# A change to a kernel

A Trainium2 kernel in Tile for eight cores. Each change is traced through the code before it is run; then its result is given, and at the end why.

## The inputs

From the reference program:

~~~python
kernel_name = 'mk_decoder_postln_d1_seqx_r2_c735e5'
~~~

The reference program's inputs, by name, type and shape, before any split over the cores:

~~~text
x: bfloat16 [16, 224, 512]
ctx_1024: bfloat16 [16, 750, 512]
L0_attn_Wq: bfloat16 [32, 32]
L0_attn_Wk: bfloat16 [32, 32]
L0_attn_Wv: bfloat16 [32, 32]
L0_attn_Wu: bfloat16 [512, 512]
L0_attn_bu: bfloat16 [512]
L0_xattn_Wq: bfloat16 [512, 512]
L0_xattn_bq: bfloat16 [512]
L0_xattn_Wk: bfloat16 [512, 512]
L0_xattn_bk: bfloat16 [512]
L0_xattn_Wv: bfloat16 [512, 512]
L0_xattn_bv: bfloat16 [512]
L0_ffn_wf: bfloat16 [512, 512]
L0_ffn_uf: bfloat16 [512, 512]
L0_ffn_bf: bfloat16 [512]
L0_ffn_wi: bfloat16 [512, 512]
L0_ffn_ui: bfloat16 [512, 512]
L0_ffn_bi: bfloat16 [512]
L0_ffn_wc: bfloat16 [512, 512]
L0_ffn_uc: bfloat16 [512, 512]
L0_ffn_bc: bfloat16 [512]
L0_ffn_wo: bfloat16 [512, 512]
L0_ffn_uo: bfloat16 [512, 512]
L0_ffn_bo: bfloat16 [512]
L0_ffn_in_c: bfloat16 [512]
~~~

## The kernel

This version passes the check below.

~~~python
from contextlib import ExitStack
import concourse.bass as bass
import concourse.tile as tile
from concourse import mybir
from concourse.kernels.custom_comms.mesh import tile_mesh_alltoall_device
F32 = mybir.dt.float32
BF = mybir.dt.bfloat16
AF = mybir.ActivationFunctionType
ALU = mybir.AluOpType
AX = mybir.AxisListType
GROUPS = [list(range(8))]
NEG = -1.0e30
D = 512
B = 224
HB = 112
T2 = 750
NB = 28
def input_shard_spec():
    return {}
def kernel(tc, ins, outs):
    nc = tc.nc
    out = outs[0]
    pid = nc.partition_id()
    pe, dve, act, pool = nc.tensor, nc.vector, nc.scalar, nc.gpsimd
    with (
        tc.sbuf_pool(name="consts", bufs=1) as cp,
        tc.sbuf_pool(name="work", bufs=2) as wp,
        tc.psum_pool(name="ps_s", bufs=2) as ps_s,
        tc.psum_pool(name="ps_m", bufs=2) as ps_m,
        tc.psum_pool(name="ps_z", bufs=1) as ps_z,
    ):
        early = ExitStack()
        ep = early.enter_context(tc.sbuf_pool(name="early", bufs=1))
        x = ins["x"]
        ctx = ins["ctx_1024"]
        dma = nc.sync
        def sb(shape, name, dt=BF, **kw):
            return cp.tile(shape, dt, name=name, **kw)
        xT = [sb([128, 4, 240], f"xT{p}") for p in range(2)]
        xn = [sb([128, 2, D], f"xn{p}") for p in range(2)]
        cT = [ep.tile([128, 4, 752], BF, name=f"cT{p}") for p in range(2)]
        cn = [ep.tile([128, 6, D], BF, name=f"cn{p}") for p in range(2)]
        def load_x(p):
            row = pid + 8 * p
            dma.dma_start_transpose(
                out=xT[p][:, :, 0:B], in_=x[bass.ds(row, 1), :, :].rearrange("o b d -> (o b) d")
            )
            dma.dma_start(
                out=xn[p][0:HB], in_=x[bass.ds(row, 1), :, :].rearrange("o (h p) d -> (o p) h d", p=HB)
            )
            for h in range(2):
                dma.dma_start(out=xn[p][HB:HB + 1, h, :], in_=ins["L0_attn_bu"][:].unsqueeze(0))
        def load_ctx_t(p):
            src = ctx[bass.ds(pid + 8 * p, 1), :, :].rearrange("o b d -> (o b) d")
            dma.dma_start_transpose(out=cT[p][:, :, 0:736], in_=src[0:736, :])
            dma.dma_start_transpose(out=cT[p][:, :, 736:752], in_=src[734:750, :])
        def load_ctx_n(p):
            src = ctx[bass.ds(pid + 8 * p, 1), :, :].rearrange("o b d -> (o b) d")
            dma.dma_start(out=cn[p][:, 0:5, :], in_=src[0:640, :].rearrange("(k p) d -> p k d", p=128))
            dma.dma_start(out=cn[p][0:110, 5, :], in_=src[640:750, :])
        slot = {"L0_attn_Wu": "sA", "L0_ffn_wo": "sA", "L0_xattn_Wq": "sB", "L0_ffn_uo": "sB"}
        def load_wT(name):
            t = sb([128, 4, D], "T_" + name, tag=slot.get(name, "T_" + name))
            dma.dma_start_transpose(out=t[:], in_=ins[name][:, :])
            return t
        def load_w(name):
            t = sb([128, 4, D], "N_" + name, tag=slot.get(name, "N_" + name))
            dma.dma_start(out=t[:], in_=ins[name][:, :].rearrange("(k p) d -> p k d", p=128))
            return t
        def load_col(name):
            t = sb([128, 4], "C_" + name)
            with nc.allow_non_contiguous_dma(reason="small bias"):
                dma.dma_start(out=t[:], in_=ins[name][:].rearrange("(k p) -> p k", p=128))
            return t
        w3 = sb([32, 3, 32], "w3")
        for i, n in enumerate(("L0_attn_Wq", "L0_attn_Wk", "L0_attn_Wv")):
            nc.scalar.dma_start(out=w3[:, i, :], in_=ins[n][:, :])
        load_x(0)
        wuT = load_wT("L0_attn_Wu")
        load_ctx_t(0)
        wq = load_w("L0_xattn_Wq")
        wk = load_w("L0_xattn_Wk")
        bq = load_col("L0_xattn_bq")
        x1s = [[sb([128, D], f"x1_{p}{i}") for i in range(2)] for p in range(2)]
        for p in range(2):
            for i in range(2):
                dma.dma_start(out=x1s[p][i][HB:HB + 1, :], in_=ins["L0_xattn_bv"][:].unsqueeze(0))
        load_ctx_n(0)
        wvT = load_wT("L0_xattn_Wv")
        load_x(1)
        gW = [load_wT("L0_ffn_w" + g) for g in "fic"]
        gb = [load_col("L0_ffn_b" + g) for g in "fic"]
        inc = load_col("L0_ffn_in_c")
        load_ctx_t(1)
        gU = [load_wT("L0_ffn_u" + g) for g in "fic"]
        load_ctx_n(1)
        woT = load_wT("L0_ffn_wo")
        uoT = load_wT("L0_ffn_uo")
        bo = sb([1, D], "bo")
        dma.dma_start(out=bo[:], in_=ins["L0_ffn_bo"][:].unsqueeze(0))
        ident = sb([128, 128], "ident")
        pool.memset(ident[:], 0.0)
        pool.affine_select(out=ident[:], in_=ident[:], pattern=[[-1, 128]], base=0, channel_multiplier=1,
                           compare_op=ALU.not_equal, fill=1.0)
        id4 = sb([32, 4, 32], "id4")
        dve.memset(id4[:], 0.0)
        dve.tensor_copy(id4[:], ident[0:32, 0:32].unsqueeze(1).to_broadcast([32, 4, 32]))
        maskS = sb([HB, 4, HB], "maskS")
        dve.memset(maskS[:], 0.0)
        pool.affine_select(out=maskS[:], in_=maskS[:], pattern=[[0, 4], [-1, HB]], base=0, channel_multiplier=1,
                           compare_op=ALU.is_ge, fill=NEG)
        oh = sb([128, 4, 128], "oh")
        dve.memset(oh[:], 0.0)
        for r in range(4):
            pool.affine_select(out=oh[32 * r:32 * r + 32], in_=oh[32 * r:32 * r + 32], pattern=[[-1, 4], [0, 128]],
                               base=0, channel_multiplier=1, compare_op=ALU.not_equal, fill=1.0)
        identb = sb([128, 128], "identb")
        pool.memset(identb[:], 0.0)
        pool.affine_select(out=identb[:], in_=identb[:], pattern=[[-1, 128]], base=0, channel_multiplier=1,
                           compare_op=ALU.not_equal, fill=1.0)
        pool.affine_select(out=identb[:, 0:HB], in_=identb[:, 0:HB], pattern=[[0, HB]], base=-HB, channel_multiplier=1,
                           compare_op=ALU.not_equal, fill=1.0)
        onesr = sb([1, 128], "onesr")
        dve.memset(onesr[:], 1.0)
        mhalf = sb([128, 2], "mhalf", F32)
        dve.memset(mhalf[:], -0.5)
        xo, qT, yT, PT0, PT1, q2T, UT, nm = [], [], [], [], [], [], [], []
        for p in range(2):
            xo.append(ep.tile([HB, 2, 16, 33], BF, name=f"xo{p}"))
            dve.memset(xo[p][:, :, :, 32:33], 1.0)
            dve.memset(xT[p][:, :, B:240], 0.0)
            qT.append(sb([128, 4, 240], f"qT{p}"))
            dve.memset(qT[p][:, :, B:240], 0.0)
            PT0.append(ep.tile([HB, 16, 240], BF, name=f"PT0{p}"))
            dve.memset(PT0[p][:, :, B:240], 0.0)
            PT1.append(sb([HB, 16, 128], f"PT1{p}"))
            dve.memset(PT1[p][:, :, HB:128], 0.0)
            nm.append(sb([HB, 2, 4, 32], f"nm{p}"))
            dve.memset(nm[p][:], 0.0)
            for lst, nme in ((yT, "yT"), (q2T, "q2T"), (UT, "UT")):
                ts = []
                for i in range(2):
                    t = sb([128, 4, 128], f"{nme}{p}{i}")
                    dve.memset(t[:, :, HB:128], 0.0)
                    ts.append(t)
                lst.append(ts)
        def misc(name, dt=F32, n=512):
            return ps_m.tile([128, n], dt, name=name, tag="misc")
        def stile(name):
            return ps_s.tile([128, 2, 512], F32, name=name, tag="S")
        wqr = sb([32, 4, 32], "wqr")
        dve.tensor_copy(wqr[:], w3[:, 0, :].unsqueeze(1).to_broadcast([32, 4, 32]))
        aq = sb([128, 128], "aq")
        wv4 = sb([128, 128], "wv4")
        dve.memset(aq[:], 0.0)
        dve.memset(wv4[:], 0.0)
        pt = misc("pa")
        pe.matmul(pt[:, 0:32], lhsT=wqr[:].rearrange("p r c -> p (r c)"), rhs=w3[:, 1, :], start=True, stop=True)
        for r in range(4):
            q = slice(32 * r, 32 * r + 32)
            (dve.tensor_scalar if r % 2 else lambda o, i, s, _, __: act.activation(o, i, AF.Copy, scale=s))(
                aq[q, q], pt[q, 0:32], float(D) ** -0.5, None, ALU.mult)
        pt = misc("pv")
        pe.matmul(pt[:, 0:32], lhsT=id4[:].rearrange("p r c -> p (r c)"), rhs=w3[:, 2, :], start=True, stop=True)
        for r in range(4):
            q = slice(32 * r, 32 * r + 32)
            dve.tensor_copy(wv4[q, q], pt[q, 0:32])
        wvu = sb([128, 4, D], "wvu")
        def fold_self():
            for g in range(4):
                pt = misc("pvu")
                pe.matmul(pt[:], lhsT=wv4[:], rhs=wuT[:, g, :], start=True, stop=True)
                act.copy(wvu[:, g, :], pt[:])
        wa = sb([128, 4, D], "wa")
        bqk = sb([128, 4], "bqk", F32)
        def fold_xattn():
            for dc in range(4):
                pt = misc("pwa")
                for k in range(4):
                    pe.matmul(pt[:], lhsT=wq[:, k, dc * 128:dc * 128 + 128], rhs=wk[:, k, :], start=(k == 0), stop=(k == 3))
                act.copy(wa[:, dc, :], pt[:])
            pt = misc("pbq")
            for dc in range(4):
                for k in range(4):
                    pe.matmul(pt[:, dc:dc + 1], lhsT=wk[:, k, dc * 128:dc * 128 + 128], rhs=bq[:, k:k + 1],
                              start=(k == 0), stop=(k == 3))
            dve.tensor_copy(bqk[:], pt[:, 0:4])
        gbs = sb([128, 3, 4], "gbs", F32)
        GS = (2.0, 2.0, 4.0)
        def prep_gates():
            for q in range(3):
                pool.tensor_scalar(gbs[:, q, :], gb[q][:], GS[q], None, ALU.mult)
            pool.tensor_scalar(gU[2][:], gU[2][:], 2.0, None, ALU.mult)
        def layernorm(dst, src, tag):
            st = wp.tile([HB, 6], F32, name="st_" + tag)
            mv = wp.tile([HB, 2], F32, name="mv_" + tag)
            rs = wp.tile([HB, 1], F32, name="rs_" + tag)
            dve.bn_stats(st[:], src)
            dve.bn_aggr(mv[:], st[:])
            pool.tensor_scalar(rs[:], mv[:, 1:2], 1e-5, None, ALU.add)
            pool.tensor_tensor(rs[:], rs[:], mhalf[0:HB, 0:1], ALU.pow)
            dve.tensor_scalar(dst, src, mv[:, 0:1], rs[:], ALU.subtract, ALU.mult)
        snd = [sb([128, 8, 4, NB], f"snd{p}") for p in range(2)]
        rcv = [sb([128, 8, 4, NB], f"rcv{p}") for p in range(2)]
        def self_attention(p):
            pool.tensor_copy(xo[p][:, :, :, 0:32], xn[p][0:HB].rearrange("p i (h c) -> p i h c", c=32))
            for gg in range(2):
                pt = misc("pq")
                for g2 in range(2):
                    pe.matmul(pt[:, g2 * B:(g2 + 1) * B], lhsT=aq[:], rhs=xT[p][:, gg * 2 + g2, 0:B], start=True, stop=True)
                act.copy(qT[p][:, gg * 2:gg * 2 + 2, 0:B], pt[:, 0:2 * B].rearrange("p (g b) -> p g b", g=2))
            nmp = wp.tile([HB, 2, 4, 4], F32, name="nmp")
            nmT = wp.tile([128, 2, HB], BF, name="nmT")
            def row_max(ib):
                for jb in range(ib + 1):
                    for u in range(2):
                        S = stile("S")
                        diag = ib == jb
                        if diag:
                            for r2 in range(2):
                                pe.matmul(S[:, r2, 0:448], lhsT=ident[0:HB, :], rhs=maskS[:].rearrange("p g j -> p (g j)"),
                                          start=True, stop=False, skip_group_check=True)
                        for g in range(4):
                            for r2 in range(2):
                                q = slice(32 * (2 * u + r2), 32 * (2 * u + r2) + 32)
                                pe.matmul(S[:, r2, g * HB:(g + 1) * HB],
                                          lhsT=qT[p][q, g, ib * HB:ib * HB + 128],
                                          rhs=xT[p][q, g, jb * HB:(jb + 1) * HB],
                                          start=(not diag and g == 0), stop=True, skip_group_check=True)
                        sv = S[0:HB, :, 0:448].rearrange("p r (g j) -> p r g j", g=4)
                        dst = nm[p][:, 0, 2 * u:2 * u + 2, 0:4] if ib == 0 else nmp[:, jb, 2 * u:2 * u + 2, :]
                        dve.tensor_reduce(dst, sv, axis=AX.X, op=ALU.max, negate=True)
                if ib:
                    dve.tensor_tensor(nm[p][:, 1, :, 0:4], nmp[:, 0], nmp[:, 1], ALU.min)
                ptb = misc("pnm", BF, 1024)
                pe.transpose(ptb[:, 0:HB], nm[p][:, ib].rearrange("p r g -> p (r g)"), ident[0:HB, 0:HB])
                dve.tensor_copy(nmT[:, ib, :], ptb[:, 0:HB])
            def exps(ib):
                for jb in range(ib + 1):
                    for u in range(2):
                        S = stile("S2")
                        for g in range(4):
                            for r2 in range(2):
                                q = slice(32 * (2 * u + r2), 32 * (2 * u + r2) + 32)
                                pe.matmul(S[:, r2, g * HB:(g + 1) * HB],
                                          lhsT=xT[p][q, g, jb * HB:jb * HB + 128],
                                          rhs=qT[p][q, g, ib * HB:(ib + 1) * HB],
                                          start=(g == 0), stop=False, skip_group_check=True)
                            for r2 in range(2):
                                q = slice(32 * (2 * u + r2), 32 * (2 * u + r2) + 32)
                                pe.matmul(S[:, r2, g * HB:(g + 1) * HB], lhsT=oh[q, g, :], rhs=nmT[q, ib, :],
                                          start=False, stop=True, skip_group_check=True)
                        sv = S[0:HB, :, 0:448].rearrange("p r (g j) -> p r g j", g=4)
                        if jb == 0:
                            dst = PT0[p][:, 8 * u:8 * u + 8, ib * HB:(ib + 1) * HB]
                        else:
                            dst = PT1[p][:, 8 * u:8 * u + 8, 0:HB]
                        act.activation(dst.rearrange("p (r g) i -> p r g i", r=2), sv, AF.Exp)
                        if ib == jb:
                            pool.affine_select(out=dst, in_=dst, pattern=[[0, 8], [1, HB]], base=0, channel_multiplier=-1,
                                               compare_op=ALU.is_ge, fill=0.0)
            def values(ib):
                Y = stile("Y")
                for r in range(4):
                    for g in range(4):
                        h, q = 4 * g + r, 4 * r + g
                        o = Y[:, h // 8, (h % 8) * 33:(h % 8) * 33 + 33]
                        first = r == 0 and g in (0, 2)
                        pe.matmul(o, lhsT=PT0[p][:, q, ib * HB:ib * HB + 128], rhs=xo[p][:, 0, h, :],
                                  start=first, stop=(ib == 0), skip_group_check=True)
                        if ib:
                            pe.matmul(o, lhsT=PT1[p][:, q, :], rhs=xo[p][:, 1, h, :],
                                      start=False, stop=True, skip_group_check=True)
                yv = Y[0:HB, :, 0:264].rearrange("p t (h c) -> p t h c", c=33)
                rec = wp.tile([HB, 2, 8], F32, name="rec")
                dve.reciprocal(rec[:], yv[:, :, :, 32])
                yn = wp.tile([HB, 2, 8, 32], BF, name="yn")
                dve.tensor_tensor(yn[:], yv[:, :, :, 0:32], rec[:].unsqueeze(3).to_broadcast([HB, 2, 8, 32]), ALU.mult)
                ptb = misc("pyt", BF, 1024)
                ynf = yn[:].rearrange("p t h c -> p (t h c)")
                for g in range(4):
                    pe.transpose(ptb[:, g * HB:(g + 1) * HB], ynf[:, g * 128:(g + 1) * 128], ident[0:HB, 0:HB])
                act.copy(yT[p][ib][:, :, 0:HB], ptb[:, 0:4 * HB].rearrange("p (g b) -> p g b", g=4))
            row_max(0)
            row_max(1)
            exps(0)
            exps(1)
            for ib in range(2):
                values(ib)
        def out_proj(p, ib):
            pt = misc("po")
            pe.matmul(pt[:], lhsT=identb[0:HB + 1, :], rhs=xn[p][0:HB + 1, ib, :], start=True, stop=False)
            for g in range(4):
                pe.matmul(pt[:], lhsT=yT[p][ib][:, g, :], rhs=wvu[:, g, :], start=False, stop=(g == 3))
            layernorm(x1s[p][ib][0:HB, :], pt[0:HB, :], "a")
        def cross_attention(p, ib):
            x1 = x1s[p][ib]
            x1T = wp.tile([128, 4, HB], BF, name="x1T")
            ptb = misc("pxt", BF, 1024)
            for k in range(4):
                pe.transpose(ptb[:, k * HB:(k + 1) * HB], x1[0:HB, k * 128:(k + 1) * 128], ident[0:HB, 0:HB])
            act.copy(x1T[:], ptb[:, 0:4 * HB].rearrange("p (k b) -> p k b", k=4))
            pt = misc("pq2")
            for dc in range(4):
                for k in range(4):
                    pe.matmul(pt[:, dc * HB:(dc + 1) * HB], lhsT=wa[:, k, dc * 128:(dc + 1) * 128], rhs=x1T[:, k, :],
                              start=(k == 0), stop=(k == 3))
            qt = q2T[p][ib]
            dve.tensor_tensor(qt[:, :, 0:HB], pt[:, 0:4 * HB].rearrange("p (k b) -> p k b", k=4),
                              bqk[:].unsqueeze(2).to_broadcast([128, 4, HB]), ALU.add)
            S = stile("Sx")
            for k in range(4):
                pe.matmul(S[:, 0, :], lhsT=qt[:, k, :], rhs=cT[p][:, k, 0:512], start=(k == 0), stop=(k == 3), skip_group_check=True)
                pe.matmul(S[:, 1, 0:224], lhsT=qt[:, k, :], rhs=cT[p][:, k, 512:736], start=(k == 0), stop=(k == 3), skip_group_check=True)
                pe.matmul(S[:, 1, 224:238], lhsT=qt[:, k, :], rhs=cT[p][:, k, 738:752], start=False, stop=(k == 3), skip_group_check=True)
            sv = S[0:HB].rearrange("p t j -> p (t j)")[:, 0:T2]
            nmx = wp.tile([HB, 1], F32, name="nmx")
            dve.tensor_reduce(nmx[:], sv, axis=AX.X, op=ALU.max, negate=True)
            P = wp.tile([HB, 768], BF, name="P")
            sm = wp.tile([HB, 1], F32, name="sm")
            act.activation(P[:, 0:T2], sv, AF.Exp, bias=nmx[:], accum_out=sm[:])
            rr = wp.tile([HB, 1], F32, name="rr")
            dve.reciprocal(rr[:], sm[:])
            dg = wp.tile([HB, HB], BF, name="dg")
            dve.tensor_scalar(dg[:], ident[0:HB, 0:HB], rr[:], None, ALU.mult)
            R = stile("R")
            for c in range(6):
                w = 128 if c < 5 else 110
                pe.matmul(R[0:w, c // 3, (c % 3) * HB:(c % 3 + 1) * HB], lhsT=P[:, c * 128:c * 128 + w], rhs=dg[:],
                          start=True, stop=True)
            PT2 = wp.tile([128, 6, HB], BF, name="PT2")
            dve.tensor_copy(PT2[:, 0:3, :], R[:, 0, 0:3 * HB].rearrange("p (k b) -> p k b", k=3))
            act.copy(PT2[:, 3:5, :], R[:, 1, 0:2 * HB].rearrange("p (k b) -> p k b", k=2))
            dve.tensor_copy(PT2[0:110, 5, :], R[0:110, 1, 2 * HB:3 * HB])
            pt = misc("pu")
            for dc in range(4):
                for c in range(6):
                    w = 128 if c < 5 else 110
                    pe.matmul(pt[:, dc * HB:(dc + 1) * HB], lhsT=cn[p][0:w, c, dc * 128:(dc + 1) * 128], rhs=PT2[0:w, c, :],
                              start=(c == 0), stop=(c == 5))
            act.copy(UT[p][ib][:, :, 0:HB], pt[:, 0:4 * HB].rearrange("p (g b) -> p g b", g=4))
            pt = misc("pxo")
            pe.matmul(pt[:], lhsT=identb[0:HB + 1, :], rhs=x1[0:HB + 1, :], start=True, stop=False)
            for k in range(4):
                pe.matmul(pt[:], lhsT=UT[p][ib][:, k, :], rhs=wvT[:, k, :], start=False, stop=(k == 3))
            x2 = wp.tile([HB, D], BF, name="x2")
            layernorm(x2[:], pt[0:HB, :], "b")
            ptb = misc("px2", BF, 1024)
            for k in range(4):
                pe.transpose(ptb[:, k * HB:(k + 1) * HB], x2[:, k * 128:(k + 1) * 128], ident[0:HB, 0:HB])
            act.copy(snd[p][:, 4 * ib:4 * ib + 4].rearrange("p s k b -> p k s b"),
                     ptb[:, 0:4 * HB].rearrange("p (k s b) -> p k s b", k=4, s=4))
        def exchange(p):
            tile_mesh_alltoall_device(
                tc,
                rcv[p][:].rearrange("p r k b -> p r (k b)"),
                snd[p][:].rearrange("p r k b -> p r (k b)"),
                replica_groups=GROUPS,
            )
        XP = [sb([128, 2, 6, 8, NB], f"XP{p}") for p in range(2)]
        def gate_inputs(p):
            for hf in range(2):
                for q in range(3):
                    pt = misc("pg")
                    for o2 in range(2):
                        oc = 2 * hf + o2
                        for k in range(4):
                            pe.matmul(pt[:, o2 * B:(o2 + 1) * B], lhsT=gW[q][:, k, oc * 128:(oc + 1) * 128], rhs=rcv[p][:, :, k, :],
                                      start=(k == 0), stop=(k == 3))
                    if q == 1:
                        for o2 in range(2):
                            act.activation(XP[p][:, hf, q * 2 + o2].rearrange("p t b -> p (t b)"), pt[:, o2 * B:(o2 + 1) * B],
                                           AF.Identity, bias=gbs[:, q, 2 * hf + o2:2 * hf + o2 + 1], scale=GS[q])
                    else:
                        dve.scalar_tensor_tensor(
                            XP[p][:, hf, q * 2:q * 2 + 2].rearrange("p o t b -> p o (t b)"),
                            pt[:, 0:2 * B].rearrange("p (o n) -> p o n", o=2), GS[q],
                            gbs[:, q, 2 * hf:2 * hf + 2].unsqueeze(2).to_broadcast([128, 2, B]), ALU.mult, ALU.add)
        state = {}
        def scan_init():
            for hf in range(2):
                s = wp.tile([128, 2, NB], F32, name=f"s{hf}")
                sbf = wp.tile([128, 2, NB], BF, name=f"sb{hf}")
                src = inc[:, 2 * hf:2 * hf + 2].unsqueeze(2).to_broadcast([128, 2, NB])
                dve.tensor_scalar(s[:], src, 2.0, None, ALU.mult)
                dve.tensor_scalar(sbf[:], src, 2.0, None, ALU.mult)
                state[hf] = (s, sbf)
        def scan(p):
            for t in range(8):
                Z = [ps_z.tile([128, 6, NB], F32, name=f"Z{hf}") for hf in range(2)]
                for hf in range(2):
                    pe.matmul(Z[hf][:], lhsT=ident[:], rhs=XP[p][:, hf, :, t, :], start=True, stop=False, skip_group_check=True)
                def mm(hf, ks):
                    for q in range(3):
                        for o2 in range(2):
                            oc = 2 * hf + o2
                            for k in ks:
                                pe.matmul(Z[hf][:, q * 2 + o2, :], lhsT=gU[q][:, k, oc * 128:(oc + 1) * 128],
                                          rhs=state[k // 2][1][:, k % 2, :], start=False, stop=(k == 3), skip_group_check=True)
                mm(0, (0, 1))
                mm(1, (0, 1))
                mm(0, (2, 3))
                mm(1, (2, 3))
                for hf in range(2):
                    s = state[hf][0]
                    G = wp.tile([128, 3, 2, NB], F32, name=f"G{hf}")
                    act.activation(G[:], Z[hf][:].rearrange("p (q o) b -> p q o b", q=3), AF.Tanh, scale=0.25)
                    bb = wp.tile([128, 2, NB], F32, name=f"bb{hf}")
                    aa = wp.tile([128, 2, NB], F32, name=f"aa{hf}")
                    dve.scalar_tensor_tensor(bb[:], G[:, 1], 1.0, G[:, 2], ALU.add, ALU.mult)
                    dve.scalar_tensor_tensor(aa[:], G[:, 0], 1.0, s[:], ALU.add, ALU.mult)
                    sn = wp.tile([128, 2, NB], F32, name=f"s{hf}")
                    sbf = wp.tile([128, 2, NB], BF, name=f"sb{hf}")
                    dve.scalar_tensor_tensor(sbf[:], aa[:], 0.5, bb[:], ALU.mult, ALU.add)
                    dve.scalar_tensor_tensor(sn[:], aa[:], 0.5, bb[:], ALU.mult, ALU.add)
                    state[hf] = (sn, sbf)
        rp = [sb([128, 4, 8, NB], f"rp{p}") for p in range(2)]
        def repack(p):
            pool.tensor_copy(rp[p][:], rcv[p][:].rearrange("p t k b -> p k t b"))
        self_attention(0)
        fold_self()
        fold_xattn()
        prep_gates()
        for ib in range(2):
            out_proj(0, ib)
        for ib in range(2):
            cross_attention(0, ib)
        exchange(0)
        gate_inputs(0)
        scan_init()
        scan(0)
        repack(0)
        self_attention(1)
        for ib in range(2):
            out_proj(1, ib)
        for ib in range(2):
            cross_attention(1, ib)
        exchange(1)
        gate_inputs(1)
        repack(1)
        scan(1)
        early.close()
        with tc.sbuf_pool(name="outp", bufs=1) as op:
            every = op.tile([HB, 4, 8, D], BF, name="every")
            H = [stile("H") for _ in range(2)]
            def rows(rt, k):
                return rp[rt // 2][:, k, (rt % 2) * 4:(rt % 2) * 4 + 4, :].rearrange("p t b -> p (t b)")
            for rt in range(4):
                hv = H[rt // 2][0:HB, rt % 2, :]
                pe.matmul(hv, lhsT=onesr[:, 0:HB], rhs=bo[:], start=True, stop=False, skip_group_check=True)
                for k in range(4):
                    pe.matmul(hv, lhsT=rows(rt, k), rhs=woT[:, k, :], start=False, stop=False, skip_group_check=True)
            c4 = sb([128, 4, 4, NB], "c4")
            for hf in range(2):
                dve.tensor_scalar(c4[:, 2 * hf:2 * hf + 2], state[hf][0][:].unsqueeze(2).to_broadcast([128, 2, 4, NB]), 0.5,
                                  None, ALU.mult)
            with tc.collective(replica_groups=GROUPS, shared_outs=[every[:]], sems=4) as cc:
                for rt in range(4):
                    hv = H[rt // 2][0:HB, rt % 2, :]
                    for k in range(4):
                        pe.matmul(hv, lhsT=c4[:, k].rearrange("p t b -> p (t b)"), rhs=uoT[:, k, :],
                                  start=False, stop=(k == 3), skip_group_check=True)
                    hh = wp.tile([HB, D], BF, name="hh")
                    act.activation(hh[:], hv, AF.Tanh)
                    yp = misc("yp")
                    for k in range(4):
                        pe.matmul(yp[0:HB, k * 128:(k + 1) * 128], lhsT=rows(rt, k), rhs=ident[:],
                                  start=(k == 0), stop=False, skip_group_check=True)
                    pe.matmul(yp[0:HB, :], lhsT=ident[0:HB, 0:HB], rhs=hh[:], start=False, stop=True, skip_group_check=True)
                    fin = wp.tile([HB, D], BF, name=f"fin{rt}")
                    layernorm(fin[:], yp[0:HB, :], "c")
                    cc.remote_dma_broadcast_einops(every[:, rt], fin[:], remote_sem=cc.sems[rt], repeat="R p f -> S p R f")
                for rt in range(4):
                    cc.wait_inc(cc.sems[rt], 16, acquire=[every[:, rt]])
            for rt in range(4):
                for t4 in range(4):
                    dma.dma_start(
                        out=out[rt * 4 + t4, :, :].rearrange("(r b) d -> b r d", b=NB),
                        in_=every[t4 * NB:(t4 + 1) * NB, rt],
                    )
~~~

## The check

Each version is built for the chip and then run in the instruction-level simulator with its race detector on. The run must end, and the outputs must be finite and agree with the reference within bounds. A version can fail by a data race, a semaphore race, a deadlock, NaN or inf, wrong values, a read of memory that it has not written, or a refusal by the build. The simulator fills memory that was never written with NaN and refuses most reads of bytes that still belong to an earlier tile. Tile gives a tile its slot at its first write; tiles of one tag take their slots in the order in which the code first writes them, while other ready work may be reordered; a deadlock over slots is found when the kernel is built. The race detector takes semaphore waits and drains, with what follows from them, as order. Queue order serves between TensorE's matmuls and transposes, except in the row-tile case below; on another engine it does not order a compute instruction's write after an earlier compute instruction's read, whatever the distance. It also counts as data races, when nothing orders them, two engines on one PSUM bank and 32-partition quadrant, reads included; two matmuls from different row tiles of one tiling mode into one bank and quadrant; and two Pool instructions in which different Q7 cores both read or both write the same 16 partitions, the cores being counted from each operand's start partition. A wait on an engine's compute instruction covers its earlier compute instructions. Most reads of SBUF or PSUM bytes last written under another tensor's name are refused, padding included.

## Change 1, to the kernel above

~~~diff
--- before.py
+++ after.py
@@ -73,26 +73,26 @@
                 dma.dma_start(out=t[:], in_=ins[name][:].rearrange("(k p) -> p k", p=128))
             return t
         w3 = sb([32, 3, 32], "w3")
+        load_x(0)
         for i, n in enumerate(("L0_attn_Wq", "L0_attn_Wk", "L0_attn_Wv")):
             nc.scalar.dma_start(out=w3[:, i, :], in_=ins[n][:, :])
-        load_x(0)
         wuT = load_wT("L0_attn_Wu")
-        load_ctx_t(0)
         wq = load_w("L0_xattn_Wq")
         wk = load_w("L0_xattn_Wk")
         bq = load_col("L0_xattn_bq")
+        load_x(1)
+        load_ctx_t(0)
         x1s = [[sb([128, D], f"x1_{p}{i}") for i in range(2)] for p in range(2)]
         for p in range(2):
             for i in range(2):
                 dma.dma_start(out=x1s[p][i][HB:HB + 1, :], in_=ins["L0_xattn_bv"][:].unsqueeze(0))
         load_ctx_n(0)
         wvT = load_wT("L0_xattn_Wv")
-        load_x(1)
         gW = [load_wT("L0_ffn_w" + g) for g in "fic"]
         gb = [load_col("L0_ffn_b" + g) for g in "fic"]
         inc = load_col("L0_ffn_in_c")
+        gU = [load_wT("L0_ffn_u" + g) for g in "fic"]
         load_ctx_t(1)
-        gU = [load_wT("L0_ffn_u" + g) for g in "fic"]
         load_ctx_n(1)
         woT = load_wT("L0_ffn_wo")
         uoT = load_wT("L0_ffn_uo")
@@ -144,7 +144,11 @@
                     dve.memset(t[:, :, HB:128], 0.0)
                     ts.append(t)
                 lst.append(ts)
-        def misc(name, dt=F32, n=512):
+        zi = [0]
+        def misc(name, dt=F32, n=512, z=False):
+            if z:
+                zi[0] ^= 1
+                return ps_z.tile([128, n], dt, name=name, tag=f"Z{zi[0]}")
             return ps_m.tile([128, n], dt, name=name, tag="misc")
         def stile(name):
             return ps_s.tile([128, 2, 512], F32, name=name, tag="S")
@@ -168,18 +172,20 @@
         wvu = sb([128, 4, D], "wvu")
         def fold_self():
             for g in range(4):
-                pt = misc("pvu")
+                pt = misc("pvu", z=True)
                 pe.matmul(pt[:], lhsT=wv4[:], rhs=wuT[:, g, :], start=True, stop=True)
                 act.copy(wvu[:, g, :], pt[:])
+                yield
         wa = sb([128, 4, D], "wa")
         bqk = sb([128, 4], "bqk", F32)
         def fold_xattn():
             for dc in range(4):
-                pt = misc("pwa")
+                pt = misc("pwa", z=True)
                 for k in range(4):
                     pe.matmul(pt[:], lhsT=wq[:, k, dc * 128:dc * 128 + 128], rhs=wk[:, k, :], start=(k == 0), stop=(k == 3))
                 act.copy(wa[:, dc, :], pt[:])
-            pt = misc("pbq")
+                yield
+            pt = misc("pbq", z=True)
             for dc in range(4):
                 for k in range(4):
                     pe.matmul(pt[:, dc:dc + 1], lhsT=wk[:, k, dc * 128:dc * 128 + 128], rhs=bq[:, k:k + 1],
@@ -190,75 +196,73 @@
         def prep_gates():
             for q in range(3):
                 pool.tensor_scalar(gbs[:, q, :], gb[q][:], GS[q], None, ALU.mult)
-            pool.tensor_scalar(gU[2][:], gU[2][:], 2.0, None, ALU.mult)
+            dve.tensor_scalar(gU[2][:], gU[2][:], 2.0, None, ALU.mult)
         def layernorm(dst, src, tag):
             st = wp.tile([HB, 6], F32, name="st_" + tag)
             mv = wp.tile([HB, 2], F32, name="mv_" + tag)
             rs = wp.tile([HB, 1], F32, name="rs_" + tag)
             dve.bn_stats(st[:], src)
             dve.bn_aggr(mv[:], st[:])
-            pool.tensor_scalar(rs[:], mv[:, 1:2], 1e-5, None, ALU.add)
+            dve.tensor_scalar(rs[:], mv[:, 1:2], 1e-5, None, ALU.add)
             pool.tensor_tensor(rs[:], rs[:], mhalf[0:HB, 0:1], ALU.pow)
             dve.tensor_scalar(dst, src, mv[:, 0:1], rs[:], ALU.subtract, ALU.mult)
         snd = [sb([128, 8, 4, NB], f"snd{p}") for p in range(2)]
         rcv = [sb([128, 8, 4, NB], f"rcv{p}") for p in range(2)]
-        def self_attention(p):
+        def self_attention(p, z):
             pool.tensor_copy(xo[p][:, :, :, 0:32], xn[p][0:HB].rearrange("p i (h c) -> p i h c", c=32))
             for gg in range(2):
-                pt = misc("pq")
+                pt = misc("pq", z=z)
                 for g2 in range(2):
                     pe.matmul(pt[:, g2 * B:(g2 + 1) * B], lhsT=aq[:], rhs=xT[p][:, gg * 2 + g2, 0:B], start=True, stop=True)
                 act.copy(qT[p][:, gg * 2:gg * 2 + 2, 0:B], pt[:, 0:2 * B].rearrange("p (g b) -> p g b", g=2))
+                yield
             nmp = wp.tile([HB, 2, 4, 4], F32, name="nmp")
             nmT = wp.tile([128, 2, HB], BF, name="nmT")
-            def row_max(ib):
-                for jb in range(ib + 1):
-                    for u in range(2):
-                        S = stile("S")
-                        diag = ib == jb
-                        if diag:
-                            for r2 in range(2):
-                                pe.matmul(S[:, r2, 0:448], lhsT=ident[0:HB, :], rhs=maskS[:].rearrange("p g j -> p (g j)"),
-                                          start=True, stop=False, skip_group_check=True)
-                        for g in range(4):
-                            for r2 in range(2):
-                                q = slice(32 * (2 * u + r2), 32 * (2 * u + r2) + 32)
-                                pe.matmul(S[:, r2, g * HB:(g + 1) * HB],
-                                          lhsT=qT[p][q, g, ib * HB:ib * HB + 128],
-                                          rhs=xT[p][q, g, jb * HB:(jb + 1) * HB],
-                                          start=(not diag and g == 0), stop=True, skip_group_check=True)
-                        sv = S[0:HB, :, 0:448].rearrange("p r (g j) -> p r g j", g=4)
-                        dst = nm[p][:, 0, 2 * u:2 * u + 2, 0:4] if ib == 0 else nmp[:, jb, 2 * u:2 * u + 2, :]
-                        dve.tensor_reduce(dst, sv, axis=AX.X, op=ALU.max, negate=True)
+            def row_max(ib, jb, u):
+                S = stile("S")
+                diag = ib == jb
+                if diag:
+                    for r2 in range(2):
+                        pe.matmul(S[:, r2, 0:448], lhsT=ident[0:HB, :], rhs=maskS[:].rearrange("p g j -> p (g j)"),
+                                  start=True, stop=False, skip_group_check=True)
+                for g in range(4):
+                    for r2 in range(2):
+                        q = slice(32 * (2 * u + r2), 32 * (2 * u + r2) + 32)
+                        pe.matmul(S[:, r2, g * HB:(g + 1) * HB],
+                                  lhsT=qT[p][q, g, ib * HB:ib * HB + 128],
+                                  rhs=xT[p][q, g, jb * HB:(jb + 1) * HB],
+                                  start=(not diag and g == 0), stop=True, skip_group_check=True)
+                sv = S[0:HB, :, 0:448].rearrange("p r (g j) -> p r g j", g=4)
+                dst = nm[p][:, 0, 2 * u:2 * u + 2, 0:4] if ib == 0 else nmp[:, jb, 2 * u:2 * u + 2, :]
+                dve.tensor_reduce(dst, sv, axis=AX.X, op=ALU.max, negate=True)
+            def max_T(ib):
                 if ib:
                     dve.tensor_tensor(nm[p][:, 1, :, 0:4], nmp[:, 0], nmp[:, 1], ALU.min)
-                ptb = misc("pnm", BF, 1024)
+                ptb = misc("pnm", BF, 1024, z=z)
                 pe.transpose(ptb[:, 0:HB], nm[p][:, ib].rearrange("p r g -> p (r g)"), ident[0:HB, 0:HB])
                 dve.tensor_copy(nmT[:, ib, :], ptb[:, 0:HB])
-            def exps(ib):
-                for jb in range(ib + 1):
-                    for u in range(2):
-                        S = stile("S2")
-                        for g in range(4):
-                            for r2 in range(2):
-                                q = slice(32 * (2 * u + r2), 32 * (2 * u + r2) + 32)
-                                pe.matmul(S[:, r2, g * HB:(g + 1) * HB],
-                                          lhsT=xT[p][q, g, jb * HB:jb * HB + 128],
-                                          rhs=qT[p][q, g, ib * HB:(ib + 1) * HB],
-                                          start=(g == 0), stop=False, skip_group_check=True)
-                            for r2 in range(2):
-                                q = slice(32 * (2 * u + r2), 32 * (2 * u + r2) + 32)
-                                pe.matmul(S[:, r2, g * HB:(g + 1) * HB], lhsT=oh[q, g, :], rhs=nmT[q, ib, :],
-                                          start=False, stop=True, skip_group_check=True)
-                        sv = S[0:HB, :, 0:448].rearrange("p r (g j) -> p r g j", g=4)
-                        if jb == 0:
-                            dst = PT0[p][:, 8 * u:8 * u + 8, ib * HB:(ib + 1) * HB]
-                        else:
-                            dst = PT1[p][:, 8 * u:8 * u + 8, 0:HB]
-                        act.activation(dst.rearrange("p (r g) i -> p r g i", r=2), sv, AF.Exp)
-                        if ib == jb:
-                            pool.affine_select(out=dst, in_=dst, pattern=[[0, 8], [1, HB]], base=0, channel_multiplier=-1,
-                                               compare_op=ALU.is_ge, fill=0.0)
+            def exps(ib, jb, u):
+                S = stile("S2")
+                for g in range(4):
+                    for r2 in range(2):
+                        q = slice(32 * (2 * u + r2), 32 * (2 * u + r2) + 32)
+                        pe.matmul(S[:, r2, g * HB:(g + 1) * HB],
+                                  lhsT=xT[p][q, g, jb * HB:jb * HB + 128],
+                                  rhs=qT[p][q, g, ib * HB:(ib + 1) * HB],
+                                  start=(g == 0), stop=False, skip_group_check=True)
+                    for r2 in range(2):
+                        q = slice(32 * (2 * u + r2), 32 * (2 * u + r2) + 32)
+                        pe.matmul(S[:, r2, g * HB:(g + 1) * HB], lhsT=oh[q, g, :], rhs=nmT[q, ib, :],
+                                  start=False, stop=True, skip_group_check=True)
+                sv = S[0:HB, :, 0:448].rearrange("p r (g j) -> p r g j", g=4)
+                if jb == 0:
+                    dst = PT0[p][:, 8 * u:8 * u + 8, ib * HB:(ib + 1) * HB]
+                else:
+                    dst = PT1[p][:, 8 * u:8 * u + 8, 0:HB]
+                act.activation(dst.rearrange("p (r g) i -> p r g i", r=2), sv, AF.Exp)
+                if ib == jb:
+                    pool.affine_select(out=dst, in_=dst, pattern=[[0, 8], [1, HB]], base=0, channel_multiplier=-1,
+                                       compare_op=ALU.is_ge, fill=0.0)
             def values(ib):
                 Y = stile("Y")
                 for r in range(4):
@@ -276,19 +280,39 @@
                 dve.reciprocal(rec[:], yv[:, :, :, 32])
                 yn = wp.tile([HB, 2, 8, 32], BF, name="yn")
                 dve.tensor_tensor(yn[:], yv[:, :, :, 0:32], rec[:].unsqueeze(3).to_broadcast([HB, 2, 8, 32]), ALU.mult)
-                ptb = misc("pyt", BF, 1024)
+                ptb = misc("pyt", BF, 1024, z=z)
                 ynf = yn[:].rearrange("p t h c -> p (t h c)")
                 for g in range(4):
                     pe.transpose(ptb[:, g * HB:(g + 1) * HB], ynf[:, g * 128:(g + 1) * 128], ident[0:HB, 0:HB])
                 act.copy(yT[p][ib][:, :, 0:HB], ptb[:, 0:4 * HB].rearrange("p (g b) -> p g b", g=4))
-            row_max(0)
-            row_max(1)
-            exps(0)
-            exps(1)
-            for ib in range(2):
-                values(ib)
-        def out_proj(p, ib):
-            pt = misc("po")
+            row_max(0, 0, 0)
+            yield
+            row_max(0, 0, 1)
+            yield
+            row_max(1, 1, 0)
+            max_T(0)
+            yield
+            row_max(1, 1, 1)
+            yield
+            exps(0, 0, 0)
+            yield
+            row_max(1, 0, 0)
+            yield
+            exps(0, 0, 1)
+            yield
+            row_max(1, 0, 1)
+            yield
+            max_T(1)
+            values(0)
+            yield
+            for jb in (1, 0):
+                for u in range(2):
+                    exps(1, jb, u)
+                    yield
+            values(1)
+            yield
+        def out_proj(p, ib, z):
+            pt = misc("po", z=z)
             pe.matmul(pt[:], lhsT=identb[0:HB + 1, :], rhs=xn[p][0:HB + 1, ib, :], start=True, stop=False)
             for g in range(4):
                 pe.matmul(pt[:], lhsT=yT[p][ib][:, g, :], rhs=wvu[:, g, :], start=False, stop=(g == 3))
@@ -300,6 +324,7 @@
             for k in range(4):
                 pe.transpose(ptb[:, k * HB:(k + 1) * HB], x1[0:HB, k * 128:(k + 1) * 128], ident[0:HB, 0:HB])
             act.copy(x1T[:], ptb[:, 0:4 * HB].rearrange("p (k b) -> p k b", k=4))
+            yield
             pt = misc("pq2")
             for dc in range(4):
                 for k in range(4):
@@ -308,6 +333,7 @@
             qt = q2T[p][ib]
             dve.tensor_tensor(qt[:, :, 0:HB], pt[:, 0:4 * HB].rearrange("p (k b) -> p k b", k=4),
                               bqk[:].unsqueeze(2).to_broadcast([128, 4, HB]), ALU.add)
+            yield
             S = stile("Sx")
             for k in range(4):
                 pe.matmul(S[:, 0, :], lhsT=qt[:, k, :], rhs=cT[p][:, k, 0:512], start=(k == 0), stop=(k == 3), skip_group_check=True)
@@ -321,17 +347,17 @@
             act.activation(P[:, 0:T2], sv, AF.Exp, bias=nmx[:], accum_out=sm[:])
             rr = wp.tile([HB, 1], F32, name="rr")
             dve.reciprocal(rr[:], sm[:])
-            dg = wp.tile([HB, HB], BF, name="dg")
-            dve.tensor_scalar(dg[:], ident[0:HB, 0:HB], rr[:], None, ALU.mult)
-            R = stile("R")
+            dve.tensor_scalar(P[:, 0:T2], P[:, 0:T2], rr[:], None, ALU.mult)
+            yield
+            ptb = misc("pR", BF, 1024)
             for c in range(6):
                 w = 128 if c < 5 else 110
-                pe.matmul(R[0:w, c // 3, (c % 3) * HB:(c % 3 + 1) * HB], lhsT=P[:, c * 128:c * 128 + w], rhs=dg[:],
-                          start=True, stop=True)
+                pe.transpose(ptb[0:w, c * HB:(c + 1) * HB], P[:, c * 128:c * 128 + w], ident[0:HB, 0:HB])
             PT2 = wp.tile([128, 6, HB], BF, name="PT2")
-            dve.tensor_copy(PT2[:, 0:3, :], R[:, 0, 0:3 * HB].rearrange("p (k b) -> p k b", k=3))
-            act.copy(PT2[:, 3:5, :], R[:, 1, 0:2 * HB].rearrange("p (k b) -> p k b", k=2))
-            dve.tensor_copy(PT2[0:110, 5, :], R[0:110, 1, 2 * HB:3 * HB])
+            dve.tensor_copy(PT2[:, 0:3, :], ptb[:, 0:3 * HB].rearrange("p (k b) -> p k b", k=3))
+            act.copy(PT2[:, 3:5, :], ptb[:, 3 * HB:5 * HB].rearrange("p (k b) -> p k b", k=2))
+            dve.tensor_copy(PT2[0:110, 5, :], ptb[0:110, 5 * HB:6 * HB])
+            yield
             pt = misc("pu")
             for dc in range(4):
                 for c in range(6):
@@ -339,17 +365,20 @@
                     pe.matmul(pt[:, dc * HB:(dc + 1) * HB], lhsT=cn[p][0:w, c, dc * 128:(dc + 1) * 128], rhs=PT2[0:w, c, :],
                               start=(c == 0), stop=(c == 5))
             act.copy(UT[p][ib][:, :, 0:HB], pt[:, 0:4 * HB].rearrange("p (g b) -> p g b", g=4))
+            yield
             pt = misc("pxo")
             pe.matmul(pt[:], lhsT=identb[0:HB + 1, :], rhs=x1[0:HB + 1, :], start=True, stop=False)
             for k in range(4):
                 pe.matmul(pt[:], lhsT=UT[p][ib][:, k, :], rhs=wvT[:, k, :], start=False, stop=(k == 3))
             x2 = wp.tile([HB, D], BF, name="x2")
             layernorm(x2[:], pt[0:HB, :], "b")
+            yield
             ptb = misc("px2", BF, 1024)
             for k in range(4):
                 pe.transpose(ptb[:, k * HB:(k + 1) * HB], x2[:, k * 128:(k + 1) * 128], ident[0:HB, 0:HB])
             act.copy(snd[p][:, 4 * ib:4 * ib + 4].rearrange("p s k b -> p k s b"),
                      ptb[:, 0:4 * HB].rearrange("p (k s b) -> p k s b", k=4, s=4))
+            yield
         def exchange(p):
             tile_mesh_alltoall_device(
                 tc,
@@ -358,24 +387,27 @@
                 replica_groups=GROUPS,
             )
         XP = [sb([128, 2, 6, 8, NB], f"XP{p}") for p in range(2)]
-        def gate_inputs(p):
+        def gate_inputs(p, th):
+            n = 4 * NB
+            ts = slice(4 * th, 4 * th + 4)
             for hf in range(2):
                 for q in range(3):
                     pt = misc("pg")
                     for o2 in range(2):
                         oc = 2 * hf + o2
                         for k in range(4):
-                            pe.matmul(pt[:, o2 * B:(o2 + 1) * B], lhsT=gW[q][:, k, oc * 128:(oc + 1) * 128], rhs=rcv[p][:, :, k, :],
-                                      start=(k == 0), stop=(k == 3))
+                            pe.matmul(pt[:, o2 * n:(o2 + 1) * n], lhsT=gW[q][:, k, oc * 128:(oc + 1) * 128],
+                                      rhs=rcv[p][:, ts, k, :], start=(k == 0), stop=(k == 3))
                     if q == 1:
                         for o2 in range(2):
-                            act.activation(XP[p][:, hf, q * 2 + o2].rearrange("p t b -> p (t b)"), pt[:, o2 * B:(o2 + 1) * B],
+                            act.activation(XP[p][:, hf, q * 2 + o2, ts, :].rearrange("p t b -> p (t b)"), pt[:, o2 * n:(o2 + 1) * n],
                                            AF.Identity, bias=gbs[:, q, 2 * hf + o2:2 * hf + o2 + 1], scale=GS[q])
                     else:
                         dve.scalar_tensor_tensor(
-                            XP[p][:, hf, q * 2:q * 2 + 2].rearrange("p o t b -> p o (t b)"),
-                            pt[:, 0:2 * B].rearrange("p (o n) -> p o n", o=2), GS[q],
-                            gbs[:, q, 2 * hf:2 * hf + 2].unsqueeze(2).to_broadcast([128, 2, B]), ALU.mult, ALU.add)
+                            XP[p][:, hf, q * 2:q * 2 + 2, ts, :].rearrange("p o t b -> p o (t b)"),
+                            pt[:, 0:2 * n].rearrange("p (o n) -> p o n", o=2), GS[q],
+                            gbs[:, q, 2 * hf:2 * hf + 2].unsqueeze(2).to_broadcast([128, 2, n]), ALU.mult, ALU.add)
+                    yield
         state = {}
         def scan_init():
             for hf in range(2):
@@ -387,9 +419,9 @@
                 state[hf] = (s, sbf)
         def scan(p):
             for t in range(8):
-                Z = [ps_z.tile([128, 6, NB], F32, name=f"Z{hf}") for hf in range(2)]
+                Z = [ps_z.tile([128, 512], F32, name=f"Zs{hf}", tag=f"Z{hf}")[:, 0:6 * NB].rearrange("p (q b) -> p q b", b=NB) for hf in range(2)]
                 for hf in range(2):
-                    pe.matmul(Z[hf][:], lhsT=ident[:], rhs=XP[p][:, hf, :, t, :], start=True, stop=False, skip_group_check=True)
+                    pe.matmul(Z[hf], lhsT=ident[:], rhs=XP[p][:, hf, :, t, :], start=True, stop=False, skip_group_check=True)
                 def mm(hf, ks):
                     for q in range(3):
                         for o2 in range(2):
@@ -404,7 +436,7 @@
                 for hf in range(2):
                     s = state[hf][0]
                     G = wp.tile([128, 3, 2, NB], F32, name=f"G{hf}")
-                    act.activation(G[:], Z[hf][:].rearrange("p (q o) b -> p q o b", q=3), AF.Tanh, scale=0.25)
+                    act.activation(G[:], Z[hf].rearrange("p (q o) b -> p q o b", q=3), AF.Tanh, scale=0.25)
                     bb = wp.tile([128, 2, NB], F32, name=f"bb{hf}")
                     aa = wp.tile([128, 2, NB], F32, name=f"aa{hf}")
                     dve.scalar_tensor_tensor(bb[:], G[:, 1], 1.0, G[:, 2], ALU.add, ALU.mult)
@@ -414,31 +446,54 @@
                     dve.scalar_tensor_tensor(sbf[:], aa[:], 0.5, bb[:], ALU.mult, ALU.add)
                     dve.scalar_tensor_tensor(sn[:], aa[:], 0.5, bb[:], ALU.mult, ALU.add)
                     state[hf] = (sn, sbf)
+                yield
         rp = [sb([128, 4, 8, NB], f"rp{p}") for p in range(2)]
         def repack(p):
             pool.tensor_copy(rp[p][:], rcv[p][:].rearrange("p t k b -> p k t b"))
-        self_attention(0)
-        fold_self()
-        fold_xattn()
+        def seq(*gens):
+            for g in gens:
+                yield from g
+        def call(f, *a):
+            f(*a)
+            yield
+        def run(*pairs):
+            live = [[g, n] for g, n in pairs]
+            while live:
+                for e in list(live):
+                    for _ in range(e[1]):
+                        if next(e[0], live) is live:
+                            live.remove(e)
+                            break
+        run((self_attention(0, False), 1), (seq(fold_self(), fold_xattn()), 1))
+        run(
+            (seq(call(out_proj, 0, 0, False), cross_attention(0, 0)), 1),
+            (seq(call(out_proj, 0, 1, False), cross_attention(0, 1)), 1),
+            (seq(self_attention(1, True), call(out_proj, 1, 0, True), call(out_proj, 1, 1, True)), 2),
+        )
+        exchange(0)
         prep_gates()
-        for ib in range(2):
-            out_proj(0, ib)
-        for ib in range(2):
-            cross_attention(0, ib)
-        exchange(0)
-        gate_inputs(0)
         scan_init()
-        scan(0)
+        for _ in gate_inputs(0, 0):
+            pass
+        def later_gates():
+            yield from gate_inputs(0, 1)
+        def second():
+            a, b = cross_attention(1, 0), cross_attention(1, 1)
+            for _ in a:
+                yield
+                if next(b, a) is a:
+                    break
+                yield
+            yield from b
+            exchange(1)
+            yield
+            yield from gate_inputs(1, 0)
+            yield from gate_inputs(1, 1)
+        run((scan(0), 1), (later_gates(), 2), (second(), 2))
         repack(0)
-        self_attention(1)
-        for ib in range(2):
-            out_proj(1, ib)
-        for ib in range(2):
-            cross_attention(1, ib)
-        exchange(1)
-        gate_inputs(1)
         repack(1)
-        scan(1)
+        for _ in scan(1):
+            pass
         early.close()
         with tc.sbuf_pool(name="outp", bufs=1) as op:
             every = op.tile([HB, 4, 8, D], BF, name="every")
~~~

### Trace

1. The hunks, in order.
- Loads: `load_x(0)` goes above the `w3` loads, `load_x(1)` and `load_ctx_t(0)` go after `bq`, and `gU` goes before `load_ctx_t(1)`.
- `misc` gains `z`, alternating tags Z1 and Z0 in `ps_z`, with full-bank tiles.
- `fold_self` and `fold_xattn` become generators on Z tiles.
- `prep_gates` and `layernorm` each move one `tensor_scalar` from pool to dve.
- `self_attention` becomes a generator with single-block `row_max` and `exps`, a new `max_T`, and a new order of calls.
- `out_proj` takes `z`.
- `cross_attention` yields. It scales `P` in place and transposes it into a BF16 bank instead of multiplying by `dg`.
- `gate_inputs` is split by `th`.
- `scan` takes Z views of full-bank tiles and yields.
- The driver interleaves generators through `run`.

2. Loads. Could a moved load wait on a slot that frees only through a later load on the same queue? The shared slots are sA (`wuT`, later `woT`) and sB (`wq`, later `uoT`). `woT` and `uoT` are still the last weight loads. `fold_self` needs `wv4` and `wuT`; `fold_xattn` needs `wq`, `wk` and `bq`. The loads that these need are all issued before `woT`, so the chain has no cycle. The moved loads write distinct tiles.

3. PSUM budget. `ps_s` has 2 slots of [128, 2, 512] F32, which is 4 banks. `ps_m` takes 2 banks. `ps_z` has tags Z0 and Z1 with one buffer each, which is 2 banks, for a total of 8. A BF16 tile of 1024 columns is 2048 bytes, one bank. This fits.

4. Z slots. Is some Z tile held across a yield while its successor is needed by its own reader? In `fold_self` the tile is written by one matmul and evacuated by `act.copy` before `yield`. The `pq`, `pnm`, `pyt` and `po` tiles likewise end inside their segment. During `run((scan(0), 1), ...)` only the scan uses Z, because `second` and `later_gates` call `misc` without `z`. Each scan step's G activation reads Z before the next step's first write. No slot cycle appears.

5. The driver. `next(e[0], live) is live` recognises an exhausted generator and removes it. `a` and `b` in `second` alternate, and `yield from b` finishes the rest. `later_gates` has 6 yields at 2 per round, so XP steps 4 to 7 are written by round 3. Scan step 4 is traced in round 5. XP steps 0 to 3 come from the plain loop over `gate_inputs(0, 0)`. The order holds.

6. `row_max` order: (0,0,0), (0,0,1), (1,1,0), then `max_T(0)`. Both u halves of `nm[p][:, 0]` are written before its transpose, and the rest of `nm` was memset. `max_T(1)` follows (1,1,0), (1,1,1), (1,0,0) and (1,0,1), so all of `nmp` is written. `qT` columns 0 to 223 come from both `gg` trips and 224 to 239 from the memset. `exps(0, 0, u)` reads `nmT[q, 0, :]`, which `max_T(0)` wrote. These close.

7. `values(0)` now runs straight after `max_T(1)`, ahead of `for jb in (1, 0)` with `exps(1, jb, u)`. What does it read? It uses `lhsT=PT0[p][:, q, ib * HB:ib * HB + 128]`, which at ib = 0 is columns 0 to 127 for each of the 16 q.

Writers of PT0 traced before that point:
- `dve.memset(PT0[p][:, :, B:240], 0.0)` writes columns 224 to 239.
- `exps(0, 0, 0)` and `exps(0, 0, 1)` write `ib * HB:(ib + 1) * HB`, columns 0 to 111, for q 0 to 7 and 8 to 15. The `affine_select` touches the same columns.

Columns 112 to 127 have no writer yet. Their only writer is `exps(1, 0, u)`, with columns 112 to 223, and it is traced after `values(0)`. In the earlier version `exps(1)` ran whole before `values(0)`, so the 16 extra columns held finite values.

8. Could scheduling hide this? The later activation writes columns that `values(0)` reads, so tracing order makes it a write after a read. It must follow the matmuls of `values(0)`, so reordering ready work cannot fill the columns first. For p = 0 the tile sits in `early` with bufs=1 and had only the two kinds of write listed, so the 16 columns per q are never-written bytes.

9. Does the surplus matter, given that Y is read as `Y[0:HB]`? The lhsT columns 112 to 127 produce Y partitions 112 to 127, which `yv` leaves out. The numeric output would be unaffected. The instruction still reads SBUF bytes that nothing wrote, which the check lists as a failure of its own. The simulator fills such bytes with NaN, so a NaN report could be the other face of the same fault.

10. `values(1)`, for comparison: columns 112 to 239 of PT0 are complete by then, and PT1 columns 112 to 127 were zeroed by its memset. That call is sound.

11. `cross_attention`. The in-place `P[:, 0:T2]` scaling has identical input and output patterns. The transposes write `ptb[0:w, c * HB:(c + 1) * HB]`, 6 × 112 = 672 columns of 1024. Each run is even in length and starts at a multiple of 224 bytes, so each pair of 2-byte elements is an aligned word, the case in which the Trainium skill's PSUM page says each element lands at its own address. Block 5 is written and read on 110 partitions. The two interleaved instances use the two `wp` buffers of `x1T`, `P`, `PT2` and `x2`. This closes.

12. The dve `tensor_scalar` on `rs` reads `mv` in SBUF and is followed by the pool `pow`; Tile supplies that cross-engine wait. The half-size `gate_inputs` uses n = 112, so `pt` spans 224 columns, and `rcv[p][:, ts, k, :]` is 4 × 28 = 112 columns. The shapes agree.

13. Weighing. Slots, banks, the driver and the gate split all close. The one fault stands on every schedule: the first `values(0)` for p = 0 reads PT0 columns 112 to 127 before any write to them. The forecast is a refused read of memory never written, with NaN on the way as the nearest alternative label.

Verdict before the run: it reads memory that it has not written, or goes out of bounds (chance of passing: 5 in 100).

### Result

The version read memory that it had not written, or went out of bounds.

~~~text
concourse.bass_interp.WorkerFailure: Worker process crashed during simulation: 1 (exit code 1), 2 (exit code 1), 3 (exit code 1), 4 (exit code 1), 5 (exit code 1), 6 (exit code 1), 7 (exit code 1), 8 (exit code 1)
Worker 1 raised RuntimeError: Attempt to read data for sbuf tensor PT00_235 (id: 46) accessed memory that's partially uninitialized
(The other workers' errors are in this exception's `raised`, and on stderr.)
~~~

## Trying a fix

Step 7 found this fault. The message's PT00_235 (id 46) is likely the p = 0 tile of `PT0`, and its partially uninitialized bytes are columns 112 to 127. The repair fills them before `values(0)`; starting the existing memset at `HB` does so for both p.

~~~diff
--- before.py
+++ after.py
@@ -133,5 +133,5 @@
             dve.memset(qT[p][:, :, B:240], 0.0)
             PT0.append(ep.tile([HB, 16, 240], BF, name=f"PT0{p}"))
-            dve.memset(PT0[p][:, :, B:240], 0.0)
+            dve.memset(PT0[p][:, :, HB:240], 0.0)
             PT1.append(sb([HB, 16, 128], f"PT1{p}"))
             dve.memset(PT1[p][:, :, HB:128], 0.0)
~~~

`values(0)` then finds zeros in columns 112 to 127, which reach only Y rows 112 to 127, and no code reads those. The memset now overlaps columns 112 to 223 of `exps(1, 0, u)`, which is traced later; Tile orders that overwrite after the memset and after the matmuls of `values(0)`. No space is added. The remaining risk is a second fault in the interleaved driver that the crash hid. Chance of passing: 85 in 100.

The patched version passed the check.

The run confirms that `values(0)` now finds every byte of its reads written, for both p, and that the interleaved driver hides no second fault the check can see; the patched version was not run on a chip. The patch cures the fault and keeps the whole change. It gives up no overlap, since `exps(1, 0, u)` already had to follow `values(0)`, and only clears more columns. A memset of `HB:128` beside the old one would also serve.

## Why change 1 failed

The deciding rule, no read of unwritten memory, comes from the check and the message; for most reads, this matmul's included, it counts every byte an operand takes in, whether or not the result is used. Before the change, `exps(1)` ran whole ahead of `values(0)`, so its columns for ib = 1 also filled the surplus of the ib = 0 read. That order, and no memset, protected these lines.

On a chip the extra columns would only reach PSUM partitions 112 to 127 of `Y`, because a matmul computes `lhsT.T @ rhs`, as the Trainium skill's TensorE page states. The code reads only `Y[0:HB]`, so the result would be unharmed and only the checker objects (not run).

The trace in hindsight. The forecast was right. Step 7 decided it by listing the writers of `PT0` ahead of the first `values(0)`; step 8 showed that the later write must follow that read, so reordering cannot supply the bytes. The result settles the nearest doubt: the read is refused rather than reported as NaN. The patched version's pass bears out step 13 in leaving slots, banks, the driver and the gate split out of the fault.

To carry over. When a change moves a consumer ahead of some producers of a shared tile, compare the full width of each read, padding columns included, with the writes that still come before it.
